# A change to a kernel

A Trainium2 kernel in raw Bass. Each change is traced through the code before it is run; then its result is given, and at the end why.

## The inputs

From the reference program:

~~~python
kernel_name = 'mk_macaron_d2_jaxref_r8_0a67de'
~~~

The reference program's inputs, by name, type and shape:

~~~text
L0_attn_hidden_states: float32 [16, 256, 256]
L0_attn_Wq: float32 [256, 1024]
L0_attn_Wk: float32 [256, 1024]
L0_attn_Wv: float32 [256, 2048]
L0_attn_Wg: float32 [256, 2048]
L0_attn_Ws: float32 [256, 1024]
L0_attn_Wo: float32 [2048, 256]
L0_attn_g_norm_weight: float32 [128]
L0_ffn_gate_w: float32 [64, 256]
L0_ffn_w_gate: float32 [64, 256, 128]
L0_ffn_w_up: float32 [64, 256, 128]
L0_ffn_w_down: float32 [64, 128, 256]
L1_attn_Wi: float32 [256, 256]
L1_attn_Wf: float32 [256, 256]
L1_attn_Wg: float32 [256, 256]
L1_attn_Wo: float32 [256, 256]
L1_attn_gnorm_w: float32 [256]
L1_ffn_lut: float32 [16]
L1_ffn_gate_idx: int32 [688, 256]
L1_ffn_up_idx: int32 [688, 256]
L1_ffn_down_idx: int32 [256, 688]
~~~

## The kernel

This version passes the check below. Parts that the changes do not touch are left out, as marked.

~~~python
# ... lines 1 to 3 stand in the diff
F32 = mybir.dt.float32
F32R = mybir.dt.float32r
U32 = mybir.dt.uint32
I32 = mybir.dt.int32
ALU = mybir.AluOpType
ACT = mybir.ActivationFunctionType
AX = mybir.AxisListType
P = 128
D = 256
DC = D // P
B, T = 16, 256
NTOK = B * T
NTILE = NTOK // P
E, F, CAP = 64, 128, 128
H, DK, DV, M = 16, 64, 128, 64
INTER = 688
NLUT = 16
FT = -(-INTER // P)
FLAST = INTER - (FT - 1) * P
WIDE = DC * H * DV
LCOL = INTER * D // (P * B)
PIECE = 2048
EPS = 1e-5
ROW = D + E
UPS = (FT - 1) * P
TAIL = 2 * UPS
UP_AT = 64
GUW = TAIL + UP_AT + FLAST
class Mem:
# ... lines 33 to 35 left out
    def sb(self, name, shape, dt=F32):
        return self.ctx.enter_context(self.nc.sbuf_tensor(self.tag + name, shape, dt))
    def ps(self, name, shape):
# ... lines 39 to 44 left out
    def sem(self, name):
        self.sems.append(self.ctx.enter_context(self.nc.semaphore(self.tag + name)))
        return self.sems[-1]
    def sem2(self, name):
        return [self.sem(name + "0"), self.sem(name + "1")]
# ... lines 50 to 55 left out
def hold(engine):
    engine.nop(nofuse=True)
def flat_rows(matrix):
    return matrix.rearrange("a b -> (a b)").rearrange("(p c) -> p c", p=P)
def constants(nc, mem):
    c = {
# ... lines 62 to 66 left out
        "slot_col": mem.sb("slot_col", [P, 1]),
        "slot_half": mem.sb("slot_half", [P, 1]),
# ... lines 69 to 72 left out
    s_set, s_cut, s_blocks, s_iota = mem.sem("c_set"), mem.sem("c_cut"), mem.sem("c_blocks"), mem.sem("c_iota")
    with nc.Block() as block:
        @block.gpsimd
        def _(pool):
# ... lines 77 to 88 left out
            for k in range(4):
                own = slice(32 * k, 32 * k + 32)
                nc.gpsimd.memset(c["earlier"][own, own], 1.0).then_inc(s_blocks, 1)
                nc.gpsimd.iota(base_i[own, :], pattern=[[0, 1]], base=1, channel_multiplier=P).then_inc(s_iota, 1)
# ... lines 93 to 96 left out
            nc.gpsimd.affine_select(out=c["earlier"][:, :], in_=c["earlier"][:, :], compare_op=ALU.is_ge, fill=0.0,
                                    base=-1, pattern=[[1, P]], channel_multiplier=-1).then_inc(s_cut, 1)
            pool.wait_ge(s_iota, 6)
            nc.gpsimd.tensor_copy(c["slot_row"][:, :], row_i[:, :]).then_inc(s_cut, 1)
            nc.gpsimd.tensor_copy(c["slot_col"][:, :], col_i[:, :]).then_inc(s_cut, 1)
            nc.gpsimd.tensor_copy(c["tile_base"][:, :], base_i[:, :]).then_inc(s_cut, 1)
            pool.wait_ge(s_cut, 7)
            nc.gpsimd.tensor_scalar(c["slot_half"][:, :], c["slot_col"][:, :], 0.5, None, ALU.add).then_inc(s_cut, 1)
            nc.gpsimd.tensor_scalar(c["slot_pad"][:, :], c["slot_col"][:, :], float(NTOK - P + 1), None, ALU.add).then_inc(s_cut, 1)
            pool.wait_ge(s_cut, 9)
    return c
def moe_router(nc, cst, tag, x_src, gate_w, rows, fresh, slot_tok, counts):
    HALF = NTILE // 2
# ... lines 110 to 116 stand in the diff
    with ExitStack() as ctx:
        mem = Mem(nc, ctx, tag)
        gw_in = mem.sb("gw_in", [E, D])
        gwT = mem.sb("gwT", [P, DC, E])
        zeros = mem.sb("zeros", [P, (NTOK // P + 1) * D // NZ]) if fresh else None
        xt = mem.sb("xt", [P, R, 2, 2, D])
        row = mem.sb("row", [P, R, 2, 2, ROW])
        bs = mem.sb("bs", [P, 2, 4, 6])
        mv = mem.sb("mv", [P, 2, 4, 2])
        ve = mem.sb("ve", [P, 2, 4])
        mean = mem.sb("mean", [P, 2, 4])
        rstd = mem.sb("rstd", [P, 2, 4])
        shift = mem.sb("shift", [P, 2, 4])
# ... lines 130 to 139 stand in the diff
        local = mem.sb("local", [P, NG, P + 2])
        reached = mem.sb("reached", [P, NG, CAP])
        holds = mem.sb("holds", [P, NG, CAP])
        passed = mem.sb("passed", [P, NG])
        under = mem.sb("under", [P, 2, 3, P])
        signs = mem.sb("signs", [P, 2, 3, P])
        count = mem.sb("count", [P, E])
        tbase = mem.sb("tbase", [P, E])
        fill = mem.sb("fill", [P, E])
        tok = mem.sb("tok", [P, E])
        bank = [mem.ps(f"bank{k}", [P, 512]) for k in range(NB)]
        psT = [bank[u].rearrange("p (c t) -> p c t", c=DC) for u in range(2)]
        psL = [bank[2 + u][:, 0:2 * E].rearrange("p (h e) -> p h e", h=2) for u in range(2)]
        psM = [bank[4 + u][:, 0:P] for u in range(2)]
        psG = mem.ps("psG", [P, DC, E])
        gw_here, gw_turned, gw_ready = mem.sem("gw_here"), mem.sem("gw_turned"), mem.sem("gw_ready")
        zero_set, zero_out = mem.sem("zero_set"), mem.sem("zero_out")
# ... lines 157 to 172 stand in the diff
            return bank[k % NB][:, 0:n * (P + 1)].rearrange("p (n t) -> p n t", t=P + 1), first, n, k % 4
# ... lines 174 to 190 stand in the diff
                def load(j):
                    if j >= R:
                        for u in range(2):
                            sp.wait_ge(normed[u], 2 * (j - R) + 2)
                        if fresh:
                            sp.wait_ge(x_kept[j % R], 32 * (j // R))
                    for u in range(2):
                        sp.dma_start(xt[:, j % R, u, :, :], xv[2 * j + u]).then_inc(x_here[j % R], 16)
                def keep(j):
                    sp.wait_ge(x_here[j % R], 32 * (j // R) + 32)
# ... lines 201 to 207 stand in the diff
                sp.dma_start(gw_in[:, :], gate_w).then_inc(gw_here, 16)
                for j in range(1, R):
                    load(j)
                if fresh:
# ... lines 212 to 232 stand in the diff
                        sp.wait_ge(x_kept[k], 32 * (NJ // R))
                    sp.wait_ge(zero_out, 16 * NZ + 32)
                for k in range(R):
                    sp.wait_ge(row_out[k], 32 * (NJ // R))
            @block.scalar
            def _(act):
                def normalise(j):
                    act.wait_ge(shift_ok, j + 1)
                    if j >= R:
                        act.wait_ge(row_out[j % R], 32 * (j // R))
                    for u in range(2):
                        for h in range(2):
                            nc.scalar.activation(row[:, j % R, u, h, 0:D], xt[:, j % R, u, h, :], ACT.Identity,
                                                 bias=shift[:, j % 2, 2 * u + h:2 * u + h + 1],
                                                 scale=rstd[:, j % 2, 2 * u + h:2 * u + h + 1]).then_inc(normed[u], 1)
                def turned_out(j):
                    for u in range(2):
                        act.wait_ge(turned[u], 4 * j + 4)
# ... lines 251 to 261 stand in the diff
                turned_out(0)
                normalise(1)
# ... lines 264 to 298 stand in the diff
            def _(pool):
# ... lines 300 to 306 stand in the diff
                        for u in range(2):
                            pool.wait_ge(normed[u], 2 * (j - 1))
                    nc.gpsimd.tensor_scalar(ve[:, k, :], mv[:, k, :, 1], EPS, None, ALU.add).then_inc(shifted, 1)
                    nc.gpsimd.tensor_scalar(mean[:, k, :], mv[:, k, :, 0], -1.0, None, ALU.mult).then_inc(shifted, 1)
                    pool.wait_ge(shifted, 2 * j + 2)
                    nc.gpsimd.tensor_tensor(out=rstd[:, k, :], in0=ve[:, k, :], in1=cst["minus_half"][:, 0:4],
                                            op=ALU.pow).then_inc(rstd_ok, 1)
# ... lines 314 to 324 stand in the diff
                    dve.wait_ge(x_here[j % R], 32 * (j // R) + 32)
                    if j >= 2:
                        dve.wait_ge(shift_ok, j - 1)
                    for k in range(4):
                        nc.vector.bn_stats(bs[:, j % 2, k, :], xt[:, j % R, k // 2, k % 2, :]).then_inc(stats, 1)
                    dve.wait_ge(stats, 4 * j + 4)
                    for k in range(4):
# ... lines 332 to 338 stand in the diff
                    for u in range(2):
                        dve.wait_ge(lg_ok[u], j + 1)
# ... lines 341 to 347 stand in the diff
                                                    in_values=lg[:, j % 2, u, h, :], imm_value=-3.0e38).then_inc(cut[u], 1)
                    for u in range(2):
                        dve.wait_ge(cut[u], 2 * j + 2)
                        if j > 0:
                            dve.wait_ge(maskT[u], j)
                        nc.vector.tensor_tensor(out=chosen[:, u, :, :], in0=left[:, u, :, :], in1=lg[:, j % 2, u, :, :],
                                                op=ALU.not_equal).then_inc(chosen_ok[u], 1)
                moments_of(0)
                moments_of(1)
                for j in range(NJ):
# ... lines 358 to 364 stand in the diff
                        at = slice((2 * j + u) * P, (2 * j + u + 1) * P)
                        nc.vector.tensor_tensor_scan(cum[:, at], cst["causal"][:, 1, :], psM[u][:, :], 0.0,
                                                     ALU.mult, ALU.add).then_inc(keyed[u], 1)
                dve.wait_ge(lo_ps, 1)
                dve.wait_ge(base_set, 1)
                nc.vector.tensor_copy(local[:, :, P + 1], psG[:, 0, 0:NG]).then_inc(lo_ok, 1)
                dve.wait_ge(lo_ok, 1)
                nc.vector.tensor_tensor(out=passed[:, :], in0=local[:, :, P - 1], in1=local[:, :, P + 1], op=ALU.add).then_inc(passed_ok, 1)
# ... lines 373 to 382 stand in the diff
                    dve.wait_ge(reached_ok, half + 1)
# ... lines 384 to 407 stand in the diff
                dve.wait_ge(tokened, 1)
                nc.vector.tensor_tensor(out=slot_tok[:, :], in0=tok[:, :], in1=fill[:, :], op=ALU.add).then_inc(tabled, 1)
                dve.wait_ge(tabled, 1)
            @block.tensor
            def _(pe):
                def turn(j):
                    for u in range(2):
                        pe.wait_ge(normed[u], 2 * j + 2)
                        if j > 0:
                            pe.wait_ge(lnT_ok[u], j)
                        for h in range(2):
                            for c in range(DC):
                                nc.tensor.transpose(psT[u][:, c, h * P:(h + 1) * P], row[:, j % R, u, h, c * P:(c + 1) * P],
                                                    cst["ident"][:, :]).then_inc(turned[u], 1)
                def score(j):
                    for u in range(2):
# ... lines 424 to 426 left out
                        for h in range(2):
                            for c in range(DC):
                                mm = nc.tensor.matmul(psL[u][:, h, :], lnT[:, u, c, h * P:(h + 1) * P], gwT[:, c, :],
                                                      start=(c == 0), stop=(c == DC - 1))
                            mm.then_inc(logits[u], 1)
                pe.wait_ge(gw_here, 16)
                for c in range(DC):
                    nc.tensor.transpose(psG[:, c, :], gw_in[:, c * P:(c + 1) * P], cst["ident"][0:E, 0:E]).then_inc(gw_turned, 1)
                turn(0)
                pe.wait_ge(gw_ready, 1)
                score(0)
                turn(1)
                for j in range(NJ):
                    if j + 1 < NJ:
                        score(j + 1)
                    for u in range(2):
                        pe.wait_ge(chosen_ok[u], j + 1)
                        if j > 0:
                            pe.wait_ge(keyed[u], j)
                        nc.tensor.transpose(psM[u][:, :], chosen[:, u, :, :].rearrange("p h e -> p (h e)"),
# ... lines 447 to 466 stand in the diff
    V = 8
    W = 4
    AHEAD = 6
    with ExitStack() as ctx:
        mem = Mem(nc, ctx, tag)
        wg = mem.sb("wg", [P, V, DC, F])
        wu = mem.sb("wu", [P, V, DC, F])
        wd = mem.sb("wd", [P, V, D])
        xg = mem.sb("xg", [P, U, ROW])
        xgT = mem.sb("xgT", [P, 2, DC, CAP])
        sil = mem.sb("sil", [P, 2, CAP])
        hT = mem.sb("hT", [P, 2, CAP])
        y = mem.sb("y", [P, W, D])
        psX = [mem.ps(f"psX{u}", [P, DC, CAP]) for u in range(2)]
        psH = [mem.ps(f"psH{u}", [P, 2, CAP]) for u in range(2)]
        psY = [mem.ps(f"psY{u}", [P, D]) for u in range(2)]
        w_here = [mem.sem(f"w_here{k}") for k in range(V)]
        got, added = pool_dma
        got0, added0 = 16 * run * (E // U), 16 * run * (E // 2)
        down = mem.sem("down")
        turned, xgT_ok, hid, silued, gated, y_ok = (
            mem.sem2(n) for n in ("turned", "xgT_ok", "hid", "silued", "gated", "y_ok"))
        streams = [stream_a, stream_b]
        if wide:
            pieces = wide
            stage = mem.sb("stage", [P, 2, PIECE])
            piece_here, piece_high, piece_low = mem.sem2("piece_here"), mem.sem("piece_high"), mem.sem("piece_low")
# ... lines 494 to 496 left out
        if groups:
            psW = [mem.ps(f"psW{u}", [P, 4 * P]) for u in range(2)]
            raw_here, raw_turned, high_ok, left_ps = mem.sem("raw_here"), mem.sem("raw_turned"), mem.sem("high_ok"), mem.sem("left_ps")
        def group_at(e):
            k, r = divmod(e - 12, 3)
            return k if e >= 12 and r == 0 and k < len(groups) else None
        def group_of(k):
            high, low, srcs, row = groups[k]
            return high, low, srcs, psW[k % 2][row:row + high.shape[0], 0:high.shape[1]]
        def half_at(e):
            k, r = divmod(e - 8, 6)
            return 2 * k + r // 2 if e >= 8 and r in (0, 2) and k < len(pieces) else None
        def half_of(h):
            src, high, low, scale = pieces[h // 2]
            at = slice((h % 2) * (PIECE // 2), (h % 2 + 1) * (PIECE // 2))
            return stage[:, (h // 2) % 2, at], high[:, at], low[:, at], scale
        wgv = w_gate.rearrange("e (c p) f -> e p c f", p=P)
        wuv = w_up.rearrange("e (c p) f -> e p c f", p=P)
        with nc.Block() as block:
            @block.sync
            def _(sp):
                for e in range(E):
# ... lines 519 to 527 left out
            def _(pool):
                def fetch(e):
                    if e >= U:
                        pool.wait_ge(y_ok[e % 2], (e - U) // 2 + 1)
                    pool.indirect_dma_start(out=xg[:, e % U, :], out_offset=None, in_=rows,
                                            in_offset=bass.IndirectOffsetOnAxis(ap=slot_tok[:, e:e + 1], axis=0)).then_inc(got[e % U], 16)
                def scatter(e):
# ... lines 535 to 538 left out
                    pool.indirect_dma_start(out=streams[u], out_offset=bass.IndirectOffsetOnAxis(ap=slot_tok[:, e:e + 1], axis=0),
                                            in_=y[:, e % W, :], in_offset=None, compute_op=ALU.add).then_inc(added[u], 16)
                for e in range(AHEAD):
                    fetch(e)
                for e in range(E):
                    if e + AHEAD < E:
                        fetch(e + AHEAD)
                    scatter(e)
                for u in range(2):
                    pool.wait_ge(added[u], added0 + 16 * (E // 2))
            @block.tensor
            def _(pe):
                def rows_turned(e):
# ... lines 552 to 555 left out
                    for c in range(DC):
                        nc.tensor.transpose(psX[u][:, c, :], xg[:, e % U, c * P:(c + 1) * P], cst["ident"][:, :]).then_inc(turned[u], 1)
                def hidden(e):
# ... lines 559 to 563 left out
                    for g, w in enumerate((wg, wu)):
                        for c in range(DC):
                            mm = nc.tensor.matmul(psH[u][:, g, :], w[:, e % V, c, :], xgT[:, u, c, :],
                                                  start=(c == 0), stop=(c == DC - 1))
                        mm.then_inc(hid[u], 1)
# ... lines 569 to 574 left out
                def turn_group(k):
                    high, low, srcs, ps = group_of(k)
# ... lines 577 to 579 left out
                    at = 0
                    for src in srcs:
                        rows, cols = src.shape
                        mm = nc.tensor.transpose(psW[k % 2][0:cols, at:at + rows], src, cst["ident"][0:rows, 0:rows])
                        at += rows
                    mm.then_inc(raw_turned, 1)
                rows_turned(0)
                for e in range(E):
                    if e + 1 < E:
# ... lines 589 to 594 left out
                result(E - 1)
            @block.scalar
            def _(act):
                def high_part(h):
                    raw, high, low, scale = half_of(h)
                    act.wait_ge(piece_here[(h // 2) % 2], 16 * (h // 4 + 1))
                    if scale is not None:
                        act.wait_ge(scales_here, 16 * 2)
                    nc.scalar.activation(high, raw, ACT.Copy, scale=1.0 if scale is None else scale).then_inc(piece_high, 1)
# ... lines 604 to 608 left out
                def rows_out(e):
# ... lines 610 to 613 left out
                    nc.scalar.activation(xgT[:, u, :, :], psX[u][:, :, :], ACT.Copy).then_inc(xgT_ok[u], 1)
                def group_high(k):
                    high, low, srcs, ps = group_of(k)
                    if low is not None:
                        act.wait_ge(raw_turned, k + 1)
                        nc.scalar.activation(high, ps, ACT.Copy).then_inc(high_ok, 1)
                rows_out(0)
                for e in range(E):
                    u, n = e % 2, e // 2
                    if e + 1 < E:
# ... lines 624 to 637 left out
            def _(dve):
                def low_part(h):
                    raw, high, low, scale = half_of(h)
                    dve.wait_ge(piece_high, h + 1)
                    if scale is None:
                        nc.vector.tensor_tensor(out=low, in0=raw, in1=high, op=ALU.subtract).then_inc(piece_low, 1)
                    else:
                        dve.wait_ge(scales_here, 16 * 2)
                        nc.vector.scalar_tensor_tensor(out=low, in0=raw, scalar=scale, in1=high, op0=ALU.mult,
                                                       op1=ALU.subtract).then_inc(piece_low, 1)
                def weighted(e):
# ... lines 649 to 652 left out
                    nc.vector.tensor_scalar(y[:, e % W, :], psY[u][:, :], xg[:, k, D + e:D + e + 1], 0.5, ALU.mult, ALU.mult).then_inc(y_ok[u], 1)
                def group_low(k):
                    high, low, srcs, ps = group_of(k)
                    if low is None:
                        dve.wait_ge(raw_turned, k + 1)
                        nc.vector.tensor_copy(high, ps).then_inc(left_ps, 1)
                    else:
                        dve.wait_ge(high_ok, 1 + sum(groups[i][1] is not None for i in range(k)))
                        nc.vector.tensor_tensor(out=low, in0=ps, in1=high, op=ALU.subtract).then_inc(left_ps, 1)
                for e in range(E):
# ... lines 663 to 666 left out
                    nc.vector.tensor_tensor(out=hT[:, u, :], in0=psH[u][:, 1, :], in1=sil[:, u, :],
                                            op=ALU.mult).then_inc(gated[u], 1)
# ... lines 669 to 674 left out
                weighted(E - 1)
        clear_semaphores(nc, mem)
def attention_weights(nc, mem, g_norm, lut):
    w = {"norm": mem.sb("g_norm", [P, 1]), "lut": mem.sb("lut_row", [P, NLUT]), "here": mem.sem("attention_weights")}
# ... lines 679 to 685 left out
def attention(nc, cst, w, tag, stream_a, stream_b, x_out, second, zero_row, indices, looked_up):
    HQ = 4
    QPB = H // HQ
    TT = T // P
    NH = HQ // 2
    N = QPB * B
    with ExitStack() as ctx:
        mem = Mem(nc, ctx, tag)
# ... lines 694 to 708 left out
        at = mem.sb("at", [P, HQ, 3 * P])
        bt = at
# ... lines 711 to 726 left out
        psA = [mem.ps(f"psA{k}", [P, 512]) for k in range(2)]
        psB = [mem.ps(f"psB{k}", [P, 512]) for k in range(2)]
        psC = [mem.ps(f"psC{k}", [P, 512]) for k in range(2)]
        psD = mem.ps("psD", [P, 2, 512])
        names = ("x_here x_out_done xs_ok xacc_ok stats moments shifted rstd_ok ln_ok ln_ps lnTh_ok lnTl_ok "
# ... lines 732 to 734 left out
                 "index_here picked looked looked_out zeroed")
        (x_here, x_out_done, xs_ok, xacc_ok, stats, moments, shifted, rstd_ok, ln_ok, ln_ps, lnTh_ok, lnTl_ok,
# ... lines 737 to 739 left out
         index_here, picked, looked, looked_out, zeroed) = (mem.sem(n) for n in names.split())
        av = stream_a[0:NTOK, :].rearrange("(b t p) d -> b p t d", t=TT, p=P)
        bv = stream_b[0:NTOK, :].rearrange("(b t p) d -> b p t d", t=TT, p=P)
        ov = x_out[0:NTOK, :].rearrange("(b t p) d -> b p t d", t=TT, p=P)
        def over_slots(stat):
            return stat[:, :].unsqueeze(2).to_broadcast([P, TT * HQ, M])
        def flat(a):
            return a.rearrange("p a b -> p (a b)")
        with nc.Block() as block:
            @block.sync
            def _(sp):
                def load(b):
# ... lines 752 to 754 left out
                    sp.dma_start(xab[:, 0, :, :], av[b]).then_inc(x_here, 16)
# ... lines 756 to 768 left out
                for b in range(B):
                    if b + 1 < B:
                        load(b + 1)
                    for t in range(TT):
                        at = (TT * b + t) * P
                        sp.dma_start(second[at:at + P, :], zero_row).then_inc(zeroed, 16)
# ... lines 775 to 778 left out
                for pad in (second, x_out):
                    sp.dma_start(pad[NTOK:NTOK + P, :], zero_row).then_inc(zeroed, 16)
                sp.wait_ge(x_out_done, 16 * B)
                sp.wait_ge(looked_out, 48 * B)
                sp.wait_ge(zeroed, 16 * (NTILE + 2))
            @block.gpsimd
            def _(pool):
                def add_stream(b):
                    pool.wait_ge(x_here, 32 * b + 32)
                    nc.gpsimd.tensor_tensor(out=xs, in0=xs, in1=xab[:, 1, :, :], op=ALU.add).then_inc(xs_ok, 1)
                def rstd_of_stream(b):
                    pool.wait_ge(moments, TT * b + TT)
                    nc.gpsimd.tensor_scalar(ve[:, :], mv[:, :, 1], EPS, None, ALU.add).then_inc(shifted, 1)
                    pool.wait_ge(shifted, b + 1)
                    nc.gpsimd.tensor_tensor(out=rstd[:, :], in0=ve[:, :], in1=cst["minus_half"][:, 0:TT], op=ALU.pow).then_inc(rstd_ok, 1)
# ... lines 794 to 798 left out
                def look_up(b, codes):
                    for c in codes:
                        if c == 0:
# ... lines 802 to 805 left out
                            nc.gpsimd.tensor_scalar(found[:, :, :], index[:, :, :], 0.0, w["lut"][:, 0:1],
                                                    ALU.is_equal, ALU.mult).then_inc(looked, 1)
                        else:
                            pool.wait_ge(looked, NLUT * b + c)
                            nc.gpsimd.tensor_scalar(pick[:, :, :], index[:, :, :], float(c), w["lut"][:, c:c + 1],
                                                    ALU.is_equal, ALU.mult).then_inc(picked, 1)
                            pool.wait_ge(picked, (NLUT - 1) * b + c)
                            nc.gpsimd.tensor_tensor(out=found[:, :, :], in0=found[:, :, :], in1=pick[:, :, :],
                                                    op=ALU.add).then_inc(looked, 1)
# ... lines 815 to 817 left out
                for n in range(N):
                    b, q = divmod(n, QPB)
# ... lines 820 to 828 left out
                    nc.gpsimd.tensor_tensor(out=flat(orstd[:, :, :]), in0=ms[:, :], in1=cst["minus_half"][:, 0:TT * HQ], op=ALU.pow).then_inc(orstd_ok, 1)
                    pool.wait_ge(orstd_ok, n + 1)
                    pool.wait_ge(o1_ok, TT * n + TT)
                    for a in range(NH):
                        part = o1[:, :, :].rearrange("p t (h v) -> p t h v", v=DV)[:, :, 2 * a:2 * a + 2, :]
                        nc.gpsimd.tensor_tensor(out=part, in0=part, in1=orstd[:, :, 2 * a:2 * a + 2].unsqueeze(3).to_broadcast([P, TT, 2, DV]),
                                                op=ALU.mult).then_inc(o2_ok, 1)
            @block.scalar
            def _(act):
                def copy(out, in_, done, scale=1.0):
                    nc.scalar.activation(out, in_, ACT.Copy, scale=scale).then_inc(done, 1)
# ... lines 840 to 847 left out
                def query(m):
                    act.wait_ge(q_ps, m + 1)
                    copy(flat(qT[:, :, :]), psA[1 - m % 2], q_ok, scale=DK ** -0.5)
# ... lines 851 to 1031 left out
            def _(pe):
                ident = cst["ident"][:, :]
                def turn_stream(b):
# ... lines 1035 to 1037 left out
                    for t in range(TT):
                        for c in range(DC):
                            mm = nc.tensor.transpose(psC[0][:, c * T + t * P:c * T + (t + 1) * P], ln[:, t, c * P:(c + 1) * P], ident)
                    mm.then_inc(ln_ps, 1)
                def project(name, dst, m, t, width, ready):
                    at_col = m % QPB * width
                    for c in range(DC):
                        mm = split_matmul(nc, dst, [lnT[:, part, c, t * P:(t + 1) * P] for part in range(2)],
# ... lines 1046 to 1049 left out
                def project_turned(name, dst, m, ready):
                    for a in range(NH):
                        col = (m % QPB * NH + a) * 2 * DK
                        for c in range(DC):
                            mm = split_matmul(nc, dst[:, a * T:(a + 1) * T], [w[name][part][:, c, col:col + 2 * DK] for part in range(2)],
# ... lines 1055 to 1084 left out
                def turn_exps(m):
                    pe.wait_ge(em_ok, m + 1)
                    for t in range(TT):
                        for a in range(NH):
                            mm = nc.tensor.transpose(psC[1][:, a * T + t * P:a * T + (t + 1) * P], em[:, t, a * P:(a + 1) * P], ident)
# ... lines 1090 to 1114 left out
                def slots_read(n):
                    if n > 0:
                        pe.wait_ge(pzt_ok, n)
                    for a in range(NH):
                        pe.wait_ge(at_ok, HQ * n + 2 * a + 2)
                        for i, (t, j) in enumerate(((0, 0), (1, 0), (1, 1))):
                            for h in (2 * a, 2 * a + 1):
                                r = (h % 2) * M
                                mm = nc.tensor.matmul(psC[0][r:r + M, a * T + t * P:a * T + (t + 1) * P], em[:, j, h * M:(h + 1) * M],
                                                      at[:, h, i * P:(i + 1) * P], start=(j == 0), stop=(j == t))
                    mm.then_inc(ok_ps, 1)
                def turn_back(n):
                    pe.wait_ge(okn_ok, n + 1)
                    pe.wait_ge(et_ok, n + 1)
                    for t in range(TT):
                        for a in range(NH):
                            mm = nc.tensor.transpose(psC[1][:, t * HQ * M + a * P:t * HQ * M + (a + 1) * P], okn[:, a, t * P:(t + 1) * P], ident)
                    mm.then_inc(okb_ps, 1)
                def turn_weights(n):
                    pe.wait_ge(pe_ok, n + 1)
                    for t in range(TT):
                        for a in range(NH):
                            mm = nc.tensor.transpose(psC[0][:, a * T + t * P:a * T + (t + 1) * P],
                                                     ez[:, t * HQ + 2 * a:t * HQ + 2 * a + 2, :].rearrange("p h m -> p (h m)"), ident)
                    mm.then_inc(ezt_ps, 1)
                def over_j(n):
# ... lines 1141 to 1143 left out
                    for h in range(HQ):
                        pe.wait_ge(bt_ok, HQ * n + h + 1)
                        for i, (t, j) in enumerate(((0, 0), (1, 0), (1, 1))):
                            mm = nc.tensor.matmul(psD[:, t, h * DV:(h + 1) * DV], bt[:, h, i * P:(i + 1) * P],
                                                  v[:, n % 2, j, h * DV:(h + 1) * DV], start=(j == 0), stop=(j == t))
                    mm.then_inc(ov_ps, 1)
                def turn_output(n):
                    for a in range(NH):
                        pe.wait_ge(o2_ok, NH * n + a + 1)
                        for h in (2 * a, 2 * a + 1):
                            for t in range(TT):
                                mm = nc.tensor.transpose(psD[:, a, (h % 2) * T + t * P:(h % 2) * T + (t + 1) * P],
                                                         o2[:, t, h * DV:(h + 1) * DV], ident)
                        mm.then_inc(ot_ps, 1)
                def output(n, bank):
                    pe.wait_ge(otl_ok, NH * n + NH)
                    for t in range(TT):
                        for h in range(HQ):
                            mm = split_matmul(nc, psA[bank][:, t * D:(t + 1) * D], [oT[:, part, h, t * P:(t + 1) * P] for part in range(2)],
# ... lines 1163 to 1214 left out
def gate_up_groups(w_gu, wguT):
    groups = []
    for c in range(DC):
# ... lines 1218 to 1220 left out
        for first in range(0, len(whole), 4):
            srcs = whole[first:first + 4]
            at, end = first * P, (first + len(srcs)) * P
# ... lines 1224 to 1229 left out
    for first in range(0, FT - 1, 2):
# ... lines 1231 to 1251 left out
def closing(nc, cst, tag, sources, x_out, wguT, wdT, whT, woT, norm_w):
# ... lines 1253 to 1256 left out
    with ExitStack() as ctx:
        mem = Mem(nc, ctx, tag)
# ... lines 1259 to 1307 left out
        with nc.Block() as block:
            @block.sync
            def _(sp):
                def load_first():
                    for k in range(2):
                        half = slice(2 * k, 2 * k + 2)
# ... lines 1314 to 1338 left out
            def _(pool):
                def add(m):
# ... lines 1341 to 1385 left out
            def _(act):
# ... lines 1387 to 1413 left out
                nc.scalar.activation(hT[32:UP_AT, 0, FT - 1, :].rearrange("p (g t) -> p g t", t=P),
                                     cst["ident"][32:UP_AT, :].unsqueeze(1).to_broadcast([UP_AT - 32, G, P]), ACT.Copy,
                                     scale=0.0).then_inc(tail_zero, 1)
# ... lines 1417 to 1448 left out
            def _(dve):
                def add_first():
                    for k in range(2):
                        half = slice(2 * k, 2 * k + 2)
# ... lines 1453 to 1517 left out
                def scans(m):
# ... lines 1519 to 1523 left out
                    for c in range(DC):
                        for b in range(SEQ):
                            at = slice(b * T, (b + 1) * T)
# ... lines 1527 to 1602 left out
            def _(pe):
# ... lines 1604 to 1610 left out
                def turn(stage, m, sums):
# ... lines 1612 to 1614 left out
                    for c in range(DC):
                        for g in range(G):
                            mm = nc.tensor.transpose(psT[c][:, g * P:(g + 1) * P], ln[:, stage, g, c * P:(c + 1) * P], cst["ident"][:, :])
                    mm.then_inc(ln_ps[stage], 1)
                def product(dst, weights, stage, ready):
                    for c in range(DC):
                        mm = split_matmul(nc, dst, [weights(part, c) for part in range(2)],
# ... lines 1622 to 1632 left out
                def down(stage, m, k):
                    pe.wait_ge(h_lo[stage], FT * m + FT - 1)
                    for g in (2 * k, 2 * k + 1):
# ... lines 1636 to 1642 left out
                        for part in range(2):
                            mm = nc.tensor.matmul(dst, hT[0:UP_AT + FLAST, 0, FT - 1, g * P:(g + 1) * P],
# ... lines 1645 to 1649 left out
                def sums(m):
                    pe.wait_ge(osum_ok, m + 1)
                    psT_free(m)
                    for g in range(G):
                        mm = nc.tensor.matmul(psT[0][:, g:g + 1], osq[:, 0, g * P:(g + 1) * P], cst["causal"][:, 1, 0:1],
# ... lines 1655 to 1722 left out
    rows = nc.dram_tensor("rows", [NTOK + P, ROW], F32, kind="Internal").ap()
    stream_a = nc.dram_tensor("stream_a", [NTOK + P, D], F32, kind="Internal").ap()
# ... lines 1725 to 1727 left out
    counts = nc.dram_tensor("counts", [E * NTOK], F32, kind="Internal").ap()
# ... lines 1729 to 1731 left out
        mem = Mem(nc, ctx)
        slot_tok = mem.sb("slot_tok", [P, E], U32)
        pool_dma = [mem.sem(f"got{k}") for k in range(8)], mem.sem2("added")
        cst = constants(nc, mem)
# ... lines 1736 to 1798 left out
~~~

## The check

Each version is built for the chip and then run in the instruction-level simulator with its race detector on. The run must end, and the outputs must be finite and agree with the reference within bounds. A version can fail by a data race, a semaphore race, a deadlock, NaN or inf, wrong values, a read of memory that it has not written, or a refusal by the build. The simulator fills memory that was never written with NaN and refuses most reads of bytes that still belong to an earlier tile.

## Change 1, to the kernel above

~~~diff
--- before.py
+++ after.py
@@ -1,3 +1,4 @@
+import itertools
 from contextlib import ExitStack
 import concourse.bass as bass
 from concourse import mybir
@@ -110,7 +111,8 @@
     NZ = 11
     NJ = HALF // 2
     R = 4
-    EARLY = 6
+    NP = 4
+    ZFIRST = 5
     NG = E // 4
     NB = 6
     TRIPLES = (range(0, 3), range(3, 6), range(6, 8), range(8, 11), range(11, 14), range(14, 16))
@@ -130,10 +132,10 @@
         lnT = mem.sb("lnT", [P, 2, DC, 2 * P])
         lg = mem.sb("lg", [P, 2, 2, 2, E])
         mx = mem.sb("mx", [P, 2, 4, 8])
-        nm = mem.sb("nm", [P, 2, 4])
+        below = mem.sb("below", [P, 2, 4, E])
         left = mem.sb("left", [P, 2, 2, E])
         chosen = mem.sb("chosen", [P, 2, 2, E])
-        ex = mem.sb("ex", [P, 2, 2, 2, E])
+        ex = mem.sb("ex", [P, 2, 4, E])
         den = mem.sb("den", [P, 2, 4])
         rden = mem.sb("rden", [P, 2, 4])
         cum = mem.sb("cum", [P, HALF * P])
@@ -157,16 +159,18 @@
         x_here, x_kept, row_out = ([mem.sem(f"{n}{k}") for k in range(R)] for n in ("x_here", "x_kept", "row_out"))
         stats, moments, shifted, rstd_ok, shift_ok = (mem.sem(n) for n in ("stats", "moments", "shifted", "rstd_ok", "shift_ok"))
         normed, turned, lnT_ok, logits, lg_ok = (mem.sem2(n) for n in ("normed", "turned", "lnT_ok", "logits", "lg_ok"))
-        top, nm_ok, exps, rden_ok, weights = (mem.sem(n) for n in ("top", "nm_ok", "exps", "rden_ok", "weights"))
+        top, below_ok, exps, den_ok, rden_ok, weights = (
+            mem.sem(n) for n in ("top", "below_ok", "exps", "den_ok", "rden_ok", "weights"))
         cut, chosen_ok, maskT, keyed = (mem.sem2(n) for n in ("cut", "chosen_ok", "maskT", "keyed"))
         local_here, base_set, lo_ps, lo_ok, passed_ok = (
             mem.sem(n) for n in ("local_here", "base_set", "lo_ps", "lo_ok", "passed_ok"))
-        cum_out = mem.sem2("cum_out")
+        cum_out = [mem.sem(f"cum_out{k}") for k in range(NP)]
         spread, reached_ok, holds_ok = (mem.sem(n) for n in ("spread", "reached_ok", "holds_ok"))
         picked, counted = (mem.sem2(n) for n in ("picked", "counted"))
         halved, filled, tokened, tabled = (mem.sem(n) for n in ("halved", "filled", "tokened", "tabled"))
-        by_half = counts.rearrange("(e h r) -> h e r", h=2, r=HALF * P)
-        by_tile = counts.rearrange("(g f h r t) -> f h r g t", f=4, h=2, r=HALF, t=P)
+        by_half = counts.rearrange("(e r h t) -> h e r t", r=HALF, h=2, t=P)
+        by_tile = counts.rearrange("(g f k t) -> f k g t", f=4, k=NTILE, t=P)
+        STEP = HALF // NP
         def picked_bank(k):
             first = TRIPLES[k // 4][0]
             n = len(TRIPLES[k // 4])
@@ -174,17 +178,28 @@
         def of_bank(table, k):
             ps, first, n, e4 = picked_bank(k)
             return table.rearrange("p (g f) -> p g f", f=4)[:, first:first + n, e4]
-        def count_back(engine, parts, r0, r1):
-            for f, h in parts:
-                at = 32 * f + HALF * h
-                engine.dma_start(local[at + r0:at + r1, :, 0:P], by_tile[f, h, r0:r1]).then_inc(local_here, 16)
-        xv = x_src.rearrange("(h j p) d -> j p h d", h=2, p=P)
-        rv = rows[0:NTOK, :].rearrange("(h j p) d -> j p h d", h=2, p=P)
+        def by_sign(k):
+            return k % 4 == 3 or (k % 4 == 1 and k // 4 < len(TRIPLES) // 2)
+        def rank(k):
+            return sum(by_sign(i) == by_sign(k) for i in range(k))
+        def counts_out(engine, piece):
+            for u in range(2):
+                engine.wait_ge(keyed[u], STEP // 2 * (piece + 1))
+            r = slice(STEP * piece, STEP * (piece + 1))
+            for h in range(2):
+                engine.dma_start(by_half[h][:, r, :], cum[h * E:(h + 1) * E, r.start * P:r.stop * P].rearrange("e (r t) -> e r t", t=P)
+                                 ).then_inc(cum_out[piece], 16)
+        def count_back(engine, piece, quarters):
+            engine.wait_ge(cum_out[piece], 32)
+            k = slice(2 * STEP * piece, 2 * STEP * (piece + 1))
+            for f in quarters:
+                engine.dma_start(local[32 * f + k.start:32 * f + k.stop, :, 0:P], by_tile[f, k]).then_inc(local_here, 16)
+        xv = x_src.rearrange("(j h p) d -> j p h d", h=2, p=P)
+        rv = rows[0:NTOK, :].rearrange("(j h p) d -> j p h d", h=2, p=P)
         if fresh:
             stream_a, stream_b = fresh
-            av = stream_a[0:NTOK, :].rearrange("(h j p) d -> j p h d", h=2, p=P)
+            av = stream_a[0:NTOK, :].rearrange("(j h p) d -> j p h d", h=2, p=P)
             zv = stream_b.rearrange("(p k r) d -> p k (r d)", p=P, k=NZ)
-        QUARTERS = [(f, h) for f in range(4) for h in range(2)]
         with nc.Block() as block:
             @block.sync
             def _(sp):
@@ -201,7 +216,7 @@
                     for u in range(2):
                         sp.dma_start(av[2 * j + u], xt[:, j % R, u, :, :]).then_inc(x_kept[j % R], 16)
                 def rows_written(j):
-                    sp.wait_ge(weights, 4 * j + 4)
+                    sp.wait_ge(weights, j + 1)
                     for u in range(2):
                         sp.dma_start(rv[2 * j + u], row[:, j % R, u, :, :]).then_inc(row_out[j % R], 16)
                 load(0)
@@ -212,21 +227,23 @@
                     sp.wait_ge(zero_set, 1)
                     sp.dma_start(stream_a[NTOK:NTOK + P, :], zeros[:, 0:D]).then_inc(zero_out, 16)
                     sp.dma_start(rows[NTOK:NTOK + P, :], zeros[:, 0:ROW]).then_inc(zero_out, 16)
-                    for k in range(NZ):
+                    for k in range(ZFIRST):
                         sp.dma_start(zv[:, k, :], zeros[:, :]).then_inc(zero_out, 16)
-                for j in range(NJ - 1):
+                for j in range(NJ):
                     if fresh and j < NJ - R:
                         keep(j)
                     rows_written(j)
                     if j + R < NJ:
                         load(j + R)
-                    if j == EARLY:
-                        sp.wait_ge(cum_out[0], 32)
-                        count_back(sp, QUARTERS, 0, 2 * EARLY)
-                rows_written(NJ - 1)
-                sp.wait_ge(cum_out[1], 32)
-                count_back(sp, QUARTERS[0:4], 2 * EARLY, HALF)
+                    piece, second = divmod(j, 2)
+                    if second and piece < NP - 1:
+                        counts_out(sp, piece)
+                    if not second and piece > 0:
+                        count_back(sp, piece - 1, range(4))
+                count_back(sp, NP - 1, (0, 1))
                 if fresh:
+                    for k in range(ZFIRST, NZ):
+                        sp.dma_start(zv[:, k, :], zeros[:, :]).then_inc(zero_out, 16)
                     for j in range(NJ - R, NJ):
                         keep(j)
                     for k in range(R):
@@ -251,11 +268,6 @@
                         if j > 0:
                             act.wait_ge(logits[u], 2 * j)
                         nc.scalar.activation(lnT[:, u, :, :], psT[u][:, :, :], ACT.Copy).then_inc(lnT_ok[u], 1)
-                def counts_out(r0, r1):
-                    for u in range(2):
-                        act.wait_ge(keyed[u], r1 // 2)
-                    for h in range(2):
-                        act.dma_start(by_half[h][:, r0 * P:r1 * P], cum[h * E:(h + 1) * E, r0 * P:r1 * P]).then_inc(cum_out[r0 > 0], 16)
                 act.wait_ge(gw_turned, DC)
                 nc.scalar.activation(gwT[:, :, :], psG[:, :, :], ACT.Copy).then_inc(gw_ready, 1)
                 normalise(0)
@@ -264,35 +276,27 @@
                 for j in range(NJ):
                     if j + 1 < NJ:
                         turned_out(j + 1)
-                    act.wait_ge(nm_ok, j + 1)
+                    act.wait_ge(below_ok, j + 1)
                     if j >= 2:
-                        act.wait_ge(weights, 4 * (j - 1))
-                    for u in range(2):
-                        for h in range(2):
-                            nc.scalar.activation(ex[:, j % 2, u, h, :], lg[:, j % 2, u, h, :], ACT.Exp,
-                                                 bias=nm[:, j % 2, 2 * u + h:2 * u + h + 1],
-                                                 accum_out=den[:, j % 2, 2 * u + h:2 * u + h + 1]).then_inc(exps, 1)
+                        act.wait_ge(weights, j - 1)
+                    nc.scalar.activation(ex[:, j % 2, :, :], below[:, j % 2, :, :], ACT.Exp).then_inc(exps, 1)
                     if j + 2 < NJ:
                         normalise(j + 2)
-                    act.wait_ge(rden_ok, j + 1)
-                    for u in range(2):
-                        for h in range(2):
-                            nc.scalar.activation(row[:, j % R, u, h, D:ROW], ex[:, j % 2, u, h, :], ACT.Copy,
-                                                 scale=rden[:, j % 2, 2 * u + h:2 * u + h + 1]).then_inc(weights, 1)
-                    if j == EARLY:
-                        counts_out(0, 2 * EARLY)
-                counts_out(2 * EARLY, HALF)
-                act.wait_ge(cum_out[1], 32)
-                count_back(act, QUARTERS[4:8], 2 * EARLY, HALF)
-                for k in range(1, 4 * len(TRIPLES), 2):
+                counts_out(act, NP - 1)
+                count_back(act, NP - 1, (2, 3))
+                act.wait_ge(passed_ok, 1)
+                act.wait_ge(local_here, 16 * 4 * NP)
+                for g in range(NG):
+                    nc.scalar.activation(local[:, g, 0:P], local[:, g, 0:P], ACT.Identity, bias=local[:, g, P + 1:P + 2]).then_inc(spread, 1)
+                for k in filter(by_sign, range(4 * len(TRIPLES))):
                     ps, first, n, e4 = picked_bank(k)
-                    act.wait_ge(picked[1], (k + 1) // 2)
-                    if k // 2 >= 2:
-                        act.wait_ge(counted[1], k // 2 - 1)
+                    act.wait_ge(picked[1], rank(k) + 1)
+                    if rank(k) >= 2:
+                        act.wait_ge(counted[1], rank(k) - 1)
                     nc.scalar.activation(of_bank(tbase[:, :], k), ps[:, :, P], ACT.Copy)
                     for r in range(n):
                         e = 4 * (first + r) + e4
-                        sign = nc.scalar.activation(signs[:, (k // 2) % 2, r, :], ps[:, r, 0:P], ACT.Sign, bias=cst["slot_half"][:, 0:1], scale=-1.0,
+                        sign = nc.scalar.activation(signs[:, rank(k) % 2, r, :], ps[:, r, 0:P], ACT.Sign, bias=cst["slot_half"][:, 0:1], scale=-1.0,
                                                     accum_out=count[:, e:e + 1])
                     sign.then_inc(counted[1], 1)
             @block.gpsimd
@@ -300,7 +304,7 @@
                 if fresh:
                     nc.gpsimd.memset(zeros[:, :], 0.0).then_inc(zero_set, 1)
                 nc.gpsimd.tensor_copy(local[:, :, P], cst["tile_base"][:, 0:1].to_broadcast([P, NG])).then_inc(base_set, 1)
-                for j in range(NJ):
+                def scales(j):
                     k = j % 2
                     pool.wait_ge(moments, 4 * j + 4)
                     if j >= 2:
@@ -314,11 +318,16 @@
                     pool.wait_ge(rstd_ok, j + 1)
                     nc.gpsimd.tensor_tensor(out=shift[:, k, :], in0=mean[:, k, :], in1=rstd[:, k, :],
                                             op=ALU.mult).then_inc(shift_ok, 1)
-                pool.wait_ge(lo_ok, 1)
-                pool.wait_ge(passed_ok, 1)
-                nc.gpsimd.tensor_tensor(out=local[:, NG // 2:NG, 0:P], in0=local[:, NG // 2:NG, 0:P],
-                                        in1=local[:, NG // 2:NG, P + 1].unsqueeze(2).to_broadcast([P, NG // 2, P]),
-                                        op=ALU.add).then_inc(spread, 1)
+                def weigh(j):
+                    pool.wait_ge(rden_ok, j + 1)
+                    nc.gpsimd.tensor_tensor(out=row[:, j % R, :, :, :].rearrange("p u h c -> p (u h) c")[:, :, D:ROW], in0=ex[:, j % 2, :, :],
+                                            in1=rden[:, j % 2, :].unsqueeze(2).to_broadcast([P, 4, E]), op=ALU.mult).then_inc(weights, 1)
+                scales(0)
+                scales(1)
+                for j in range(NJ):
+                    if j + 2 < NJ:
+                        scales(j + 2)
+                    weigh(j)
             @block.vector
             def _(dve):
                 def moments_of(j):
@@ -332,7 +341,7 @@
                         nc.vector.bn_aggr(mv[:, j % 2, k, :], bs[:, j % 2, k, :]).then_inc(moments, 1)
                 def choose(j):
                     if j >= 2:
-                        dve.wait_ge(exps, 4 * (j - 1))
+                        dve.wait_ge(exps, j - 1)
                     for u in range(2):
                         dve.wait_ge(logits[u], 2 * j + 2)
                         nc.vector.tensor_copy(lg[:, j % 2, u, :, :], psL[u][:, :, :]).then_inc(lg_ok[u], 1)
@@ -341,7 +350,8 @@
                         for h in range(2):
                             nc.vector.max(out=mx[:, j % 2, 2 * u + h, :], in_=lg[:, j % 2, u, h, :]).then_inc(top, 1)
                     dve.wait_ge(top, 4 * j + 4)
-                    nc.vector.tensor_scalar(nm[:, j % 2, :], mx[:, j % 2, :, 0], -1.0, None, ALU.mult).then_inc(nm_ok, 1)
+                    nc.vector.tensor_tensor(out=below[:, j % 2, :, :], in0=lg[:, j % 2, :, :, :].rearrange("p u h e -> p (u h) e"),
+                                            in1=mx[:, j % 2, :, 0].unsqueeze(2).to_broadcast([P, 4, E]), op=ALU.subtract).then_inc(below_ok, 1)
                     for u in range(2):
                         for h in range(2):
                             nc.vector.match_replace(out=left[:, u, h, :], in_to_replace=mx[:, j % 2, 2 * u + h, :],
@@ -358,7 +368,11 @@
                     choose(j)
                     if j + 2 < NJ:
                         moments_of(j + 2)
-                    dve.wait_ge(exps, 4 * j + 4)
+                    dve.wait_ge(exps, j + 1)
+                    if j >= 2:
+                        dve.wait_ge(weights, j - 1)
+                    nc.vector.reduce_sum(den[:, j % 2, :], ex[:, j % 2, :, :], axis=AX.X).then_inc(den_ok, 1)
+                    dve.wait_ge(den_ok, j + 1)
                     nc.vector.reciprocal(rden[:, j % 2, :], den[:, j % 2, :]).then_inc(rden_ok, 1)
                     for u in range(2):
                         dve.wait_ge(maskT[u], j + 1)
@@ -373,10 +387,6 @@
                 dve.wait_ge(passed_ok, 1)
                 for half in range(2):
                     own = slice(half * (NG // 2), (half + 1) * (NG // 2))
-                    if half == 0:
-                        nc.vector.tensor_tensor(out=local[:, own, 0:P], in0=local[:, own, 0:P],
-                                                in1=local[:, own, P + 1].unsqueeze(2).to_broadcast([P, NG // 2, P]),
-                                                op=ALU.add).then_inc(spread, 1)
                     nc.vector.tensor_tensor(out=reached[:, own, :], in0=cst["slot_row"][:, :].unsqueeze(1).to_broadcast([P, NG // 2, CAP]),
                                             in1=local[:, own, P + 1].unsqueeze(2).to_broadcast([P, NG // 2, CAP]),
                                             op=ALU.is_ge).then_inc(reached_ok, 1)
@@ -384,24 +394,26 @@
                     for g in range(own.start, own.stop):
                         nc.vector.scalar_tensor_tensor(out=holds[:, g, :], in0=cst["slot_row"][:, :], scalar=passed[:, g:g + 1],
                                                        in1=reached[:, g, :], op0=ALU.is_lt, op1=ALU.mult).then_inc(holds_ok, 1)
-                for k in range(0, 4 * len(TRIPLES), 2):
+                for k in itertools.filterfalse(by_sign, range(4 * len(TRIPLES))):
                     ps, first, n, e4 = picked_bank(k)
-                    dve.wait_ge(picked[0], k // 2 + 1)
-                    if k // 2 >= 2:
-                        dve.wait_ge(counted[0], k // 2 - 1)
+                    dve.wait_ge(picked[0], rank(k) + 1)
+                    if rank(k) >= 2:
+                        dve.wait_ge(counted[0], rank(k) - 1)
                     nc.vector.tensor_copy(of_bank(tbase[:, :], k), ps[:, :, P])
                     for r in range(n):
                         e = 4 * (first + r) + e4
-                        under_slot = nc.vector.scalar_tensor_tensor(out=under[:, (k // 2) % 2, r, :], in0=ps[:, r, 0:P], scalar=cst["slot_col"][:, 0:1],
+                        under_slot = nc.vector.scalar_tensor_tensor(out=under[:, rank(k) % 2, r, :], in0=ps[:, r, 0:P], scalar=cst["slot_col"][:, 0:1],
                                                                     in1=cst["causal"][:, 1, :], op0=ALU.is_le, op1=ALU.mult,
                                                                     accum_out=count[:, e:e + 1])
                     under_slot.then_inc(counted[0], 1)
-                by_sign = count[:, :].rearrange("p (g f) -> p g f", f=2)[:, :, 1]
                 for u in range(2):
-                    dve.wait_ge(counted[u], 2 * len(TRIPLES))
-                nc.vector.tensor_scalar(by_sign, by_sign, 0.5, float(P // 2), ALU.mult, ALU.add).then_inc(halved, 1)
+                    dve.wait_ge(counted[u], sum(by_sign(k) == (u == 1) for k in range(4 * len(TRIPLES))))
+                split = TRIPLES[len(TRIPLES) // 2].start
+                by_four = count[:, :].rearrange("p (g f) -> p g f", f=4)
+                for signed in (by_four[:, 0:split, 1], by_four[:, :, 3]):
+                    nc.vector.tensor_scalar(signed, signed, 0.5, float(P // 2), ALU.mult, ALU.add).then_inc(halved, 1)
                 nc.vector.tensor_scalar(fill[:, :], tbase[:, :], 0.0, cst["slot_pad"][:, 0:1], ALU.is_equal, ALU.mult).then_inc(filled, 1)
-                dve.wait_ge(halved, 1)
+                dve.wait_ge(halved, 2)
                 nc.vector.scalar_tensor_tensor(out=tok[:, :], in0=count[:, :], scalar=-1.0, in1=tbase[:, :],
                                                op0=ALU.add, op1=ALU.add).then_inc(tokened, 1)
                 dve.wait_ge(filled, 1)
@@ -447,20 +459,20 @@
                                             cst["ident"][:, :]).then_inc(maskT[u], 1)
                     if j + 2 < NJ:
                         turn(j + 2)
-                pe.wait_ge(local_here, 16 * 16)
+                pe.wait_ge(local_here, 16 * 4 * NP)
                 nc.tensor.matmul(psG[:, 0, 0:NG], cst["earlier"][:, :], local[:, :, P - 1], start=True, stop=True).then_inc(lo_ps, 1)
                 for u in range(2):
                     pe.wait_ge(keyed[u], NJ)
                 for k in range(4 * len(TRIPLES)):
                     ps, first, n, e4 = picked_bank(k)
                     pe.wait_ge(holds_ok, first + n)
-                    pe.wait_ge(spread, 1 if first + n <= NG // 2 else 2)
+                    pe.wait_ge(spread, first + n)
                     if k >= NB:
-                        pe.wait_ge(counted[k % 2], (k - NB) // 2 + 1)
+                        pe.wait_ge(counted[by_sign(k - NB)], rank(k - NB) + 1)
                     own = slice(32 * e4, 32 * e4 + 32)
                     for r in range(n):
                         mm = nc.tensor.matmul(ps[:, r, :], holds[own, first + r, :], local[own, first + r, 0:P + 1], start=True, stop=True)
-                    mm.then_inc(picked[k % 2], 1)
+                    mm.then_inc(picked[by_sign(k)], 1)
         clear_semaphores(nc, mem)
 def moe_experts(nc, cst, tag, rows, w_gate, w_up, w_down, slot_tok, stream_a, stream_b, pool_dma, run, wide=None, scales_here=None, turns=None):
     U = 8
~~~

### Trace

1. The diff in order.
 - Import of `itertools`. Constants `NP = 4`, `ZFIRST = 5`; `EARLY` goes.
 - `nm` becomes `below` [P,2,4,E]; `ex` becomes [P,2,4,E].
 - Semaphores: `below_ok` for `nm_ok`, new `den_ok`, `cum_out` now four.
 - Views `by_half`, `by_tile`, `xv`, `rv`, `av` use tile order (j h). Helpers `by_sign`, `rank`, `counts_out`, `count_back`.
 - sync: `weights` threshold `j + 1`, counts in four pieces, the first three stored here and reloaded, with half of the last reloaded, zero DMAs split 5 and 6.
 - scalar: one Exp per trip, weights copy removed, last piece's counts, 16 in-place adds on `local`, sign banks by `rank`.
 - gpsimd: `scales` and `weigh`; the spread add goes.
 - vector: `below` subtract, `reduce_sum` into `den`, spread add removed, `by_four` halving.
 - tensor: thresholds on `local_here`, `spread`, `counted`, and the index of the `picked` that it raises.

2. Layout. NTILE=32, HALF=16, NJ=8, STEP=4. Is token order still consistent? `xv[2j+u]` with half h is tile 2(2j+u)+h. `cum[h*E+e, r*P+t]` goes to `by_half` "(e r h t)", offset 4096e+256r+128h+t, which is e*NTOK plus the token. `by_tile` "(g f k t)" gives e=4g+f and tile k on partition 32f+k. The base iota is 1+128k within each block of 32, so partition order is token order. `rv` and `av` use the same grouping. Inferred sizes are e=64 and g=16, both exact. Piece 1 stores r 4..7, tiles 8..15, and reads back k 8..15. It agrees.

3. DMA shapes: store [64,4,128] on both sides; reload [8,16,128] into `local[32f+8p : 32f+8p+8, :, 0:P]`. Partition is dim 0, inner runs are 512 bytes. Legal for the sync and scalar queues.

4. Are counts ordered? `counts_out` waits `keyed[u] >= 2(piece+1)`: piece 0 needs trips 0 and 1, piece 3 needs 8. Each piece has its own semaphore, two DMAs of 16, and `engine.wait_ge(cum_out[piece], 32)` is the full total, which the Trainium skill's DMA page requires before data counts as landed. `local_here` receives 3*4 + 2 + 2 = 16 DMAs, 256 in all, and the waits ask 16*4*4 = 256. No partial sum is waited on, so other increments cannot meet it.

5. Can sync block the pipeline? At j=1 it waits `keyed` 2. By then it has issued loads through 5 and row stores through 1. Vector trip 1 needs `moments_of(3)`, already loaded; tensor trip 1 needs `score(2)`, whose `normalise(2)` needs no row store. At j=5 it waits 6: `moments_of(7)` is loaded since j=3, and `normalise(6)` needs row store 2. Reloads at j=2, 4, 6 wait on DMAs issued already. After the loop, sync waits `cum_out[3]`, issued by scalar, which needs `keyed` 8 and nothing further from sync. No cycle there.

6. Cycle among gpsimd, scalar and vector? Gpsimd does scales 0, 1, then scales(2), weigh(0), scales(3), weigh(1). `scales(j+2)` needs `moments_of(j+2)`, which vector issues after `choose(j)` and before its `exps` wait, and `normed` 2(j+1), meaning `normalise(j)`, from scalar trip j-2. `choose(j)` waits `exps` j-1, an earlier trip. Scalar's Exp at j waits `weights >= j - 1`, weigh(j-2), which precedes scales(j+2). `normalise(j+2)` comes after Exp(j) and needs scales(j+2), then row store j-2, whose wait is `weights` j-1. Trip 7: no scales, weigh(7) needs only `rden_ok` 8. It flows.

7. Double buffers, trip 2 on slot 0.
 - `below` write: `exps >= 1` says Exp(0) has read it.
 - `ex` write: `weights >= 1` covers weigh(0); `reduce_sum` of trip 0 is covered because `rden_ok` and hence `weights` follow `den_ok`.
 - `den`, `rden` rewrite: vector waits `weights >= 1`; weigh(0) waited on rden(0), which had read `den`.
 - `lg` rewrite: subtract(0) precedes Exp(0); the `not_equal` of trip 0 completed before `maskT`, which vector waited on.
 - `mx` rewrite: `cut` and `exps` cover both readers.

 Same-engine reads after writes: subtract follows waits on `lg_ok` and `top`; `dve.wait_ge(den_ok, j + 1)` stands between sum and reciprocal, which the Trainium skill's VectorE page demands since DRAIN is no fence.

8. `row` columns D:ROW are now written by gpsimd, which has no `row_out` wait. For j=4, slot 0, is store 0 finished? Scalar's `normalise(4)` waits `row_out[0] >= 32`; then normed, transposes, `lnT_ok`, logits, subtract, Exp, sum, reciprocal, `rden_ok` 5, weigh(4). The wait is inherited by that chain. The store of row j likewise waits `weights` j+1, which follows `normalise(j)`. Both halves are covered.

9. Operands. `weigh` uses SBUF only, so gpsimd can reach its operands; (u h) merges because strides are 2*ROW and ROW. `mx[:, j%2, :, 0]` with a broadcast is [P,4,E]; all inputs start at partition 0. The sum over X takes [P,4,E] to [P,4] in fp32. Softmax is still exp(lg - max) over its sum.

10. Spread. Scalar adds `local[:, g, P+1]` in place to columns 0:P. Could it corrupt `passed`, which reads column P-1? `act.wait_ge(passed_ok, 1)` closes that; the `lo_ps` matmul read came earlier in that chain. P+1 was complete since vector waited `lo_ok`. Vector's later reads touch P+1 only, not written. Column P comes from `base_set`, which vector waited on before `passed`. Tensor waits `spread >= first + n`, at most 16, and 16 increments come. Adding these exact integers in fp32 loses nothing, since they and their sums stay below 2^24.

11. Bank split. `by_sign` is true for 1,3,5,7,9,11,15,19,23: 9 banks; vector gets 15. k=6: waits `counted[0]` ≥ 1, the reader of k=0. k=19 waits for k=13, class 0, ranks below being 0,2,4,6,8,10,12: rank 7, threshold 8. Right. Bool indexing into a two-item list works. `signs` and `under` slots alternate by rank and wait rank-1, so the user two ranks back is done. Each bank has one reader between two writes, and the writer waits on it, so no PSUM collision. In-order consumers give no cycle.

12. Halving. Signed experts are g 0..7 at f=1 and all g at f=3; `split = TRIPLES[3].start` = 8 matches. Final waits are 15 and 9; `halved` 2 is met by two instructions. The old local named `by_sign` is removed, so the function name is not shadowed.

13. Zeros and leftovers. Five plus six DMAs plus two give 16*11+32, the final wait. Nothing inside the router reads stream_b. `EARLY`, `QUARTERS` and `nm` have no printed use left. Growth is about 2 KiB and three semaphores; the total cannot be formed because persistent buffers are left out.

14. Forecast. The riskiest access is gpsimd's write into `row`, closed through `act.wait_ge(row_out[j % R], 32 * (j // R))` and its chain to `rden_ok`; next is the in-place add on `local`, closed by `passed_ok`. No fault was found, so a pass is expected, with memory space the residual doubt.

Verdict before the run: it passes the check (chance of passing: 88 in 100).

### Result

The version passed the check. It also gave the right result on a Trainium2 chip.

## Why change 1 passed

A near version failed with a data race:

~~~text
RaceCondition: Single-core race (core 0)
WRITE(r1_local) without proper synchronization with prior op READ(r1_local) which is DVE instruction #202, but this WRITE is only synchronized with DVE instructions through #201.
Prior Instruction I-866 : DVE TensorTensor wait:S[r1_lo_ok]>=1 out=[dt.float32@r1_passed_set:[[16, 128], [1, 16]]] in=[dt.float32@r1_local_set+127:[[2080, 128], [130, 16]], dt.float32@r1_local_set+129:[[2080, 128], [130, 16]]] op=AluOpType.add  update:S[r1_passed_ok]++1
[cut]
~~~

From that version to this one:

~~~diff
--- before.py
+++ after.py
@@ -285,5 +285,5 @@
                 counts_out(act, NP - 1)
                 count_back(act, NP - 1, (2, 3))
-                act.wait_ge(lo_ok, 1)
+                act.wait_ge(passed_ok, 1)
                 act.wait_ge(local_here, 16 * 4 * NP)
                 for g in range(NG):
~~~

The scalar loop rewrites `local[:, g, 0:P]` in place, while vector's add that makes `passed` reads `local[:, :, P - 1]`, column 127 of each group. That is the only column that the loop writes and the add reads: the add's other input is column `P + 1`, which the loop only reads.

Vector issues the `tensor_copy` that raises `lo_ok`, then the add that raises `passed_ok`. A wait on `lo_ok` therefore proves that the copy finished, but not the add. In the near version scalar waited on that. The message names the read, DVE #202 (I-866), with inputs at offsets 127 and 129, and says the write is synchronized only through #201. The printed part does not name the writer; it is likely scalar's Identity activation, the first write after the changed wait.

`act.wait_ge(passed_ok, 1)` puts #202 before the write. The same wait covers the tensor engine's `lo_ps` read of that column, since vector waited on `lo_ps` before the copy. The base kernel also had both spread adds, on gpsimd and vector, behind `passed_ok`.

The deciding rule comes from the message and the code; the Trainium skill agrees that engines order themselves only through semaphores. The near version on a chip: not run.

The trace in hindsight. The forecast was right. Step 10 decided it: it asked whether the in-place add could corrupt `passed` and closed it with `passed_ok`, the very line the near version lacked. Step 14 put the gpsimd write into `row` first and this access second.

Recounted: 16 reload DMAs give 256; nine sign banks and 15 for vector; threshold 8 at k=19; 13 zero DMAs give 208 = 16*11+32.

Step 2 inferred the view sizes, step 5 leaned on `score`, whose waits are left out, and step 13 left the space total open. The build and the run settle space and the absence of a deadlock for this version.

To carry over. When an in-place update moves to another engine, check that its wait covers the last reader of the overwritten columns, not just an instruction issued before that reader.
